# Cross-attention, layer norm, top-2 mixture of experts and shared gated feed-forward

A Trainium2 kernel in raw Bass, and a series of changes to it. Each change is traced through the code, then its result is given.

Five engine programs run side by side and are ordered only by semaphores. The first part follows `ORDER`: for each of four groups of 512 tokens it computes attention, the residual and the layer norm, interleaved with the shared feed-forward, and then chooses two experts per token. Weighted rows are scattered by indirect DMA into `xs_dram`, sorted by expert into 39 slots of 128 rows. A second pipeline takes one slot per tile: sp loads `xin`, PE transposes and multiplies with the owner's weights, ACT copies `xinT` and applies Silu, DVE adds biases, copies `h1T` and multiplies, and sp stores `y`, with the buffers of a tile in one of three slots. The last part gathers each token's two rows from `ys_dram`, adds them to `x` and stores the output.

## The inputs

The reference program's inputs, by name, type and shape:

~~~text
x: float32 [2, 1024, 256]
ctx_1024: float32 [2, 154, 256]
mask_BxSxS2_bk0: bool [2, 1024, 154]
L0_xattn_W_attn: float32 [256, 512]
L0_ffn_gate_w: float32 [8, 256]
L0_ffn_w1: float32 [8, 256, 256]
L0_ffn_b1: float32 [8, 256]
L0_ffn_w2: float32 [8, 256, 256]
L0_ffn_b2: float32 [8, 256]
L0_ffn_w3: float32 [8, 256, 256]
L0_ffn_b3: float32 [8, 256]
L0_ffn_sw1: float32 [512, 256]
L0_ffn_sw2: float32 [512, 256]
L0_ffn_sw3: float32 [256, 512]
~~~

## The kernel

This version passes the check below.

~~~python
import numpy as np
import concourse.bass as bass
from concourse import mybir
from contextlib import ExitStack
F32 = mybir.dt.float32
BF16 = mybir.dt.bfloat16
I32 = mybir.dt.int32
U8 = mybir.dt.uint8
U32 = mybir.dt.uint32
ALU = mybir.AluOpType
ACT = mybir.ActivationFunctionType
AX = mybir.AxisListType
B, S, KEYS, D = 2, 1024, 154, 256
H, E, TOP, I = 256, 8, 2, 512
P = 128
KD = D // P
TILES = B * S // P
G = 4
GROUPS = TILES // G
GT = G * P
IC = I // P
SLOTS = TOP * TILES + E - 1
U = 3
assert SLOTS % U == 0
XR = 8
GR = 4
EPS = 1e-5
FAR = -1e30
ORDER = [("qk", 0), ("pt", 0), ("pv", 0), ("ht", 0)]
ORDER += [("qk", 1), ("s", 0, 0), ("pt", 1), ("s", 0, 1), ("pv", 1), ("s", 0, 2), ("ht", 1)]
ORDER += [("qk", 2), ("s", 0, 3), ("pt", 2), ("zo", 0), ("pv", 2), ("s", 1, 0), ("ht", 2)]
ORDER += [("qk", 3), ("s", 1, 1), ("pt", 3), ("s", 1, 2), ("pv", 3), ("s", 1, 3), ("ht", 3)]
ORDER += [("choose",), ("zo", 1), ("place",)]
ORDER += [("xs", 0), ("s", 2, 0), ("xs", 1), ("s", 2, 1), ("xs", 2), ("s", 2, 2), ("xs", 3), ("s", 2, 3)]
ORDER += [("xs", 4), ("zo", 2), ("xs", 5), ("xs", 6), ("xs", 7)]
ORDER += [("s", 3, 0), ("s", 3, 1), ("s", 3, 2), ("s", 3, 3), ("zo", 3)]
def build(nc, x_in, xt_in, ctx_in, mask_in, wa_in, wb_in, gate_in, w13_in, b13_in, w2_in, b2_in,
          sw1_in, sw2_in, sw3_in, out, xs_dram, ys_dram):
    stack = ExitStack()
    with stack:
        def sb(name, shape, dt=F32):
            return stack.enter_context(nc.sbuf_tensor(name, shape, dt))
        def ps(name, shape, dt=F32):
            return stack.enter_context(nc.psum_tensor(name, shape, dt))
        def sem(name):
            return stack.enter_context(nc.semaphore(name))
        ident = sb("ident", [P, P])
        before = sb("before", [P, P], BF16)
        ones = sb("ones", [P, P], BF16)
        expert8 = sb("expert8", [P, E])
        slot_no = sb("slot_no", [1, SLOTS])
        half = sb("half", [P, G])
        zeros = sb("zeros", [P, D])
        w13 = sb("w13", [P, E, KD, 2 * H])
        w2 = sb("w2", [P, E, KD, D])
        sw1 = sb("sw1", [P, KD, I])
        sw2 = sb("sw2", [P, KD, I])
        sw3 = sb("sw3", [P, IC, D])
        b13 = sb("b13", [P, E, 2 * H])
        b2 = sb("b2", [P, E, D])
        gate = sb("gate", [P, KD, E])
        waT = sb("waT", [P, KD, D])
        wb = sb("wb", [P, KD, D])
        wbT = sb("wbT", [P, KD, D])
        def views(name, sizes, arena=None):
            n = sum(int(np.prod(shape)) for shape in sizes.values())
            arena = arena if arena is not None else sb(name, [P, n])
            found, at = {}, 0
            for key, shape in sizes.items():
                size = int(np.prod(shape))
                ap = arena[:, at:at + size]
                if len(shape) > 1:
                    names = "abcd"[:len(shape)]
                    ap = ap.rearrange(f"p ({' '.join(names)}) -> p {' '.join(names)}", **dict(zip(names, shape)))
                found[key] = ap
                at += size
            return arena, found
        arena, early = views("arena", {
            "ctx": (B, 2, D), "ctxc": (B, 2, D), "ctxT": (B, KD, 2 * P), "ctxcT": (B, KD, 2 * P), "ew": (B, 2, D),
            "xT": (KD, 2, GT), "masked": (G, KEYS), "expd": (G, KEYS), "prob": (G, 2 * P), "probT": (2, GT)})
        _, late = views("arena", {
            "xs": (XR, D), "xin": (U, D), "xinT": (U, KD, P), "u13": (U, 2 * H), "h1": (U, H), "h1T": (U, KD, P),
            "x2": (U, D), "y": (U, D), "yg": (GR, TOP, D)}, arena)
        ctx, ctxc, ctxT, ctxcT, ew = (early[k] for k in ("ctx", "ctxc", "ctxT", "ctxcT", "ew"))
        xT, masked, expd, prob, probT = (early[k] for k in ("xT", "masked", "expd", "prob", "probT"))
        xs, xin, xinT, u13, h1, h1T, x2, y, yg = late.values()
        x = sb("x", [P, TILES, D])
        mask = sb("mask", [P, TILES, KEYS], U8)
        h = sb("h", [P, TILES, D])
        hT = sb("hT", [P, GROUPS, KD, GT])
        bstat = sb("bstat", [P, 6])
        wstat = sb("wstat", [P, 6, 6])
        wmean = sb("wmean", [P, 6, 2])
        stat = sb("stat", [P, G, 6])
        mean = sb("mean", [P, 2, G, 2])
        vare = sb("vare", [P, 2, G])
        rstd = sb("rstd", [P, 2, G])
        top = sb("top", [P, G])
        nbias = sb("nbias", [P, G])
        total = sb("total", [P, G])
        scaled = sb("scaled", [P, G])
        rinv = sb("rinv", [P, G])
        gated = sb("gated", [P, 2, GT])
        hz = sb("hz", [P, IC, GT])
        logit = sb("logit", [P, TILES, E])
        best = sb("best", [P, TOP, TILES])
        equal = sb("equal", [P, TILES, E])
        number = sb("number", [P, TILES])
        chosen = sb("chosen", [P, TOP, TILES, E])
        rest = sb("rest", [P, TILES, E])
        expl = sb("expl", [P, TILES, E])
        part = sb("part", [P, TILES, E])
        weight = sb("weight", [P, TOP, TILES])
        lsum = sb("lsum", [P, TILES])
        either = sb("either", [P, TILES + 1, E], BF16)
        count = sb("count", [P, E], I32)
        ntile = sb("ntile", [P, E], I32)
        cum = sb("cum", [P, 4, E // 2 + E])
        base = sb("base", [P, E])
        spot = sb("spot", [P, TILES, E])
        place = sb("place", [P, TOP, TILES])
        place_i = sb("place_i", [P, TOP, TILES], U32)
        ended = sb("ended", [1, SLOTS, E])
        owner_f = sb("owner_f", [1, SLOTS])
        owner = sb("owner", [1, SLOTS], I32)
        pA = ps("pA", [P, G, D])
        pT = ps("pT", [P, 2, 512])
        pZ = ps("pZ", [P, 2, 512])
        pO = ps("pO", [P, G, D])
        pU = [pA[:, 0:2, :].rearrange("p a b -> p (a b)"), pA[:, 2:4, :].rearrange("p a b -> p (a b)"), pT[:, 0, :]]
        pXT = pT[:, 1, 0:KD * P]
        pHT = pZ[:, 0, 0:KD * P]
        p2 = [pZ[:, 1, 0:D], pO[:, 0, :], pO[:, 2, :]]
        s_const = sem("s_const")
        s_sel = sem("s_sel")
        s_x = [sem(f"s_xload{g}") for g in range(GROUPS)]
        s_xT = [sem(f"s_xT{g}") for g in range(2)]
        s_ctx = sem("s_ctx")
        s_ctx0 = sem("s_ctx0")
        s_wa = sem("s_wa")
        s_mask = sem("s_mask")
        s_gate = sem("s_gate")
        s_sw = sem("s_sw")
        s_we = sem("s_we")
        s_fill = sem("s_fill")
        s_center = sem("s_center")
        s_prepT = sem("s_prepT")
        s_prepE = sem("s_prepE")
        s_ewT = sem("s_ewT")
        s_ew = sem("s_ew")
        s_var = sem("s_var")
        s_eps = sem("s_eps")
        s_rstd = sem("s_rstd")
        s_qk = sem("s_qk")
        s_masked = sem("s_masked")
        s_nbias = sem("s_nbias")
        s_exp = sem("s_exp")
        s_prob = sem("s_prob")
        s_pt = sem("s_pt")
        s_ptA = sem("s_ptA")
        s_ptD = sem("s_ptD")
        s_pv = sem("s_pv")
        s_x1 = sem("s_x1")
        s_h = sem("s_h")
        s_ht = sem("s_ht")
        s_hTa = sem("s_hTa")
        s_hTd = sem("s_hTd")
        s_lg = sem("s_lg")
        s_logit = sem("s_logit")
        s_z1 = sem("s_z1")
        s_z2 = sem("s_z2")
        s_gated = sem("s_gated")
        s_hz = sem("s_hz")
        s_zo = sem("s_zo")
        s_zadd = sem("s_zadd")
        s_lmax = sem("s_lmax")
        s_expl = sem("s_expl")
        s_either = sem("s_either")
        s_rank = sem("s_rank")
        s_owner = sem("s_owner")
        s_xs = sem("s_xs")
        s_scat = [sem(f"s_scat{i}") for i in range(XR)]
        s_xin = [sem(f"s_xin{i}") for i in range(U)]
        s_xinP = sem("s_xinP")
        s_xinT = sem("s_xinT")
        s_u = sem("s_u")
        s_u13 = sem("s_u13")
        s_h1 = sem("s_h1")
        s_h1P = sem("s_h1P")
        s_h1T = sem("s_h1T")
        s_p2 = sem("s_p2")
        s_x2 = sem("s_x2")
        s_y = sem("s_y")
        s_yout = [sem(f"s_yout{i}") for i in range(U)]
        s_yg = [sem(f"s_yg{i}") for i in range(GR)]
        s_sum = sem("s_sum")
        s_out = sem("s_out")
        s_dve = sem("s_dve")
        xT_v = xt_in.rearrange("(k p) n -> p k n", p=P)
        x_v = x_in.rearrange("(t p) d -> p t d", p=P)
        xs_v = xs_dram.rearrange("(j p) d -> j p d", p=P)
        ys_v = ys_dram.rearrange("(j p) d -> j p d", p=P)
        out_v = out.rearrange("(t p) d -> t p d", p=P)
        block = stack.enter_context(nc.Block())
        @block.sync
        def _(sp):
            def load_group(g):
                if g >= 2:
                    sp.wait_ge(s_pv, g - 1)
                sp.dma_start(xT[:, :, g % 2, :], xT_v[:, :, g * GT:(g + 1) * GT]).then_inc(s_xT[g % 2], 16)
                sp.dma_start(x[:, g * G:(g + 1) * G, :], x_v[:, g * G:(g + 1) * G, :]).then_inc(s_x[g], 16)
            sp.wait_ge(s_ctx0, 1)
            sp.dma_start(ctx[:, :, 0, :], ctx_in[:, 0:P, :].rearrange("b p d -> p b d")).then_inc(s_ctx, 16)
            sp.dma_start(ctx[0:KEYS - P, :, 1, :], ctx_in[:, P:KEYS, :].rearrange("b p d -> p b d")).then_inc(s_ctx, 16)
            load_group(0)
            sp.dma_start(mask[:], mask_in).then_inc(s_mask, 16)
            sp.dma_start(gate[:], gate_in).then_inc(s_gate, 16)
            load_group(1)
            sp.dma_start(sw1[:], sw1_in).then_inc(s_sw, 16)
            sp.dma_start(sw2[:], sw2_in).then_inc(s_sw, 16)
            sp.dma_start(sw3[:], sw3_in).then_inc(s_sw, 16)
            load_group(2)
            load_group(3)
            sp.wait_ge(s_const, 1)
            sp.dma_start(xs_dram.rearrange("(j p) d -> p j d", p=P),
                         zeros[:].rearrange("p (o d) -> p o d", o=1).to_broadcast([P, SLOTS, D])).then_inc(s_fill, 16)
            sp.dma_start(w13[:], w13_in).then_inc(s_we, 16)
            sp.dma_start(w2[:], w2_in).then_inc(s_we, 16)
            sp.dma_start(b13[:], b13_in.to_broadcast([P, E, 2 * H])).then_inc(s_we, 16)
            sp.dma_start(b2[:], b2_in.to_broadcast([P, E, D])).then_inc(s_we, 16)
            for i in range(XR):
                sp.wait_ge(s_scat[i], 16 * (TOP * TILES // XR))
            def load(j, s):
                sp.dma_start(xin[:, s, :], xs_v[j]).then_inc(s_xin[s], 16)
            def store(j, s):
                sp.wait_ge(s_y, j + 1)
                sp.dma_start(ys_v[j], y[:, s, :]).then_inc(s_yout[s], 16)
            for j in range(U):
                load(j, j)
            def tile(j, s, first=False, last=False):
                if not last:
                    sp.wait_ge(s_xinP, j + 1)
                    load(j + U, s)
                if not (first and s < 2):
                    store(j - 2, (s + 1) % U)
            for s in range(U):
                tile(s, s, first=True)
            with sp.Fori(1, SLOTS // U - 1) as n:
                for s in range(U):
                    tile(n * U + s, s)
            for s in range(U):
                tile(SLOTS - U + s, s, last=True)
            store(SLOTS - 2, U - 2)
            store(SLOTS - 1, U - 1)
            for t in range(TILES):
                sp.wait_ge(s_sum, t + 1)
                sp.dma_start(out_v[t], x[:, t, :]).then_inc(s_out, 16)
            sp.wait_ge(s_out, 16 * TILES)
        @block.gpsimd
        def _(pool):
            nc.gpsimd.memset(ctx[:], 0.0).then_inc(s_ctx0, 1)
            nc.gpsimd.memset(ident[:], 0.0).then_inc(s_sel, 1)
            nc.gpsimd.memset(ones[:], 1.0).then_inc(s_sel, 1)
            nc.gpsimd.memset(half[:], -0.5).then_inc(s_sel, 1)
            nc.gpsimd.memset(prob[:], 0.0).then_inc(s_sel, 1)
            nc.gpsimd.memset(either[:], 0.0).then_inc(s_sel, 1)
            nc.gpsimd.memset(cum[:], 0.0).then_inc(s_sel, 1)
            nc.gpsimd.iota(expert8[:], pattern=[[1, E]], base=-E, channel_multiplier=0,
                           allow_small_or_imprecise_dtypes=True).then_inc(s_sel, 1)
            nc.gpsimd.iota(slot_no[:], pattern=[[1, SLOTS]], base=0, channel_multiplier=0,
                           allow_small_or_imprecise_dtypes=True).then_inc(s_sel, 1)
            pool.wait_ge(s_sel, 8)
            nc.gpsimd.affine_select(out=ident[:], in_=ident[:], compare_op=ALU.not_equal, fill=1.0, base=0,
                                    pattern=[[-1, P]], channel_multiplier=1).then_inc(s_sel, 1)
            nc.gpsimd.affine_select(out=before[:], in_=ones[:], compare_op=ALU.is_gt, fill=0.0, base=0,
                                    pattern=[[1, P]], channel_multiplier=-1).then_inc(s_sel, 1)
            nc.gpsimd.memset(zeros[:], 0.0).then_inc(s_const, 1)
            for stage in ORDER:
                if stage[0] in ("qk", "pv"):
                    n = 2 * stage[1] + (stage[0] == "pv")
                    if n == 0:
                        pool.wait_ge(s_sel, 10)
                    pool.wait_ge(s_var, n + 1)
                    nc.gpsimd.tensor_tensor(rstd[:, n % 2, :], vare[:, n % 2, :], half[:], ALU.pow).then_inc(s_rstd, 1)
            pool.wait_ge(s_fill, 16)
            for n in range(TOP * TILES):
                t, k = n // TOP, n % TOP
                pool.wait_ge(s_xs, n + 1)
                nc.gpsimd.indirect_dma_start(
                    out=xs_dram, out_offset=bass.IndirectOffsetOnAxis(ap=place_i[:, k, t:t + 1], axis=0),
                    in_=xs[:, n % XR, :], in_offset=None).then_inc(s_scat[n % XR], 16)
            for s in range(U):
                pool.wait_ge(s_yout[s], 16 * (SLOTS // U))
            for t in range(TILES):
                if t >= GR:
                    pool.wait_ge(s_sum, t - GR + 1)
                for k in range(TOP):
                    nc.gpsimd.indirect_dma_start(
                        out=yg[:, t % GR, k, :], out_offset=None, in_=ys_dram,
                        in_offset=bass.IndirectOffsetOnAxis(ap=place_i[:, k, t:t + 1], axis=0)
                    ).then_inc(s_yg[t % GR], 16)
        @block.scalar
        def _(act):
            act.dma_start(waT[:], wa_in).then_inc(s_wa, 16)
            act.dma_start(wb[:], wb_in).then_inc(s_wa, 16)
            for n, (dst, bank) in enumerate([(ctxT[:, 0], 0), (ctxT[:, 1], 1), (ctxcT[:, 0], 0), (ctxcT[:, 1], 1), (wbT[:], 0)]):
                act.wait_ge(s_prepT, n + 1)
                nc.scalar.activation(dst.rearrange("p k n -> p (k n)"), pT[:, bank, :], ACT.Copy).then_inc(s_prepE, 1)
            for b in range(B):
                act.wait_ge(s_ewT, b + 1)
                nc.scalar.activation(ew[:, b].rearrange("p k n -> p (k n)"), pZ[:, b, :], ACT.Copy).then_inc(s_ew, 1)
            n_s = 0
            for stage in ORDER:
                name, g = stage[0], stage[1] if len(stage) > 1 else None
                if name == "qk":
                    act.wait_ge(s_nbias, g + 1)
                    if g:
                        act.wait_ge(s_prob, g)
                    for i in range(G):
                        nc.scalar.activation(expd[:, i, :], masked[:, i, :], ACT.Exp, bias=nbias[:, i:i + 1],
                                             scale=rstd[:, 0, i:i + 1], accum_out=total[:, i:i + 1]).then_inc(s_exp, 1)
                if name == "pt":
                    act.wait_ge(s_pt, g + 1)
                    if g:
                        act.wait_ge(s_pv, g)
                    nc.scalar.activation(probT[:, 0, :], pT[:, 0, :], ACT.Copy).then_inc(s_ptA, 1)
                if name == "ht":
                    act.wait_ge(s_ht, g + 1)
                    nc.scalar.activation(hT[:, g, 0, :], pT[:, 0, :], ACT.Copy).then_inc(s_hTa, 1)
                if name == "s":
                    act.wait_ge(s_z1, n_s + 1)
                    if n_s >= 2:
                        act.wait_ge(s_hz, n_s - 1)
                    nc.scalar.activation(gated[:, n_s % 2, :], pZ[:, 0, :], ACT.Silu).then_inc(s_gated, 1)
                    n_s += 1
                if name == "choose":
                    act.wait_ge(s_lmax, 1)
                    nc.scalar.activation(expl[:], part[:], ACT.Exp).then_inc(s_expl, 1)
            def xin_copy(j, s):
                act.wait_ge(s_xinP, j + 1)
                nc.scalar.activation(xinT[:, s].rearrange("p k n -> p (k n)"), pXT, ACT.Copy).then_inc(s_xinT, 1)
            xin_copy(0, 0)
            xin_copy(1, 1)
            def tile(j, s, more):
                if more:
                    xin_copy(j + 2, (s + 2) % U)
                act.wait_ge(s_u13, j + 1)
                nc.scalar.activation(h1[:, s, :], u13[:, s, 0:H], ACT.Silu).then_inc(s_h1, 1)
            with act.Fori(0, SLOTS // U - 1) as n:
                for s in range(U):
                    tile(n * U + s, s, True)
            for s in range(U):
                tile(SLOTS - U + s, s, s < U - 2)
        @block.tensor
        def _(pe):
            pe.wait_ge(s_sel, 10)
            pe.wait_ge(s_ctx, 32)
            def turn(dst, src):
                return nc.tensor.transpose(dst, src, ident[:])
            for n, (src, bank) in enumerate([(ctx[:, 0], 0), (ctx[:, 1], 1), (ctxc[:, 0], 0), (ctxc[:, 1], 1), (wb, 0)]):
                if n >= 2:
                    pe.wait_ge(s_prepE, n - 1)
                    pe.wait_ge(s_center, min(n - 1, 3))
                for k in range(KD):
                    for c in range(2):
                        last = turn(pT[:, bank, (2 * k + c) * P:(2 * k + c + 1) * P], src[:, c, k * P:(k + 1) * P])
                last.then_inc(s_prepT, 1)
            pe.wait_ge(s_wa, 32)
            for b in range(B):
                for c in range(2):
                    for k in range(KD):
                        last = nc.tensor.matmul(pZ[:, b, c * D:(c + 1) * D], ctxT[:, b, k, c * P:(c + 1) * P], waT[:, k, :],
                                                start=(k == 0), stop=(k == KD - 1))
                last.then_inc(s_ewT, 1)
            pe.wait_ge(s_prepE, 5)
            pe.wait_ge(s_ew, 2)
            n_s = n_z = 0
            for stage in ORDER:
                name, g = stage[0], stage[1] if len(stage) > 1 else None
                b = g // (GROUPS // B) if g is not None else None
                if name == "qk":
                    pe.wait_ge(s_xT[g % 2], 16 * (g // 2 + 1))
                    if g:
                        pe.wait_ge(s_x1, g)
                    for i in range(G):
                        for k in range(KD):
                            last = nc.tensor.matmul(pA[:, i, 0:KEYS], xT[:, k, g % 2, i * P:(i + 1) * P],
                                                    ctxcT[:, b, k, 0:KEYS], start=(k == 0), stop=(k == KD - 1))
                    last.then_inc(s_qk, 1)
                if name == "pt":
                    pe.wait_ge(s_prob, g + 1)
                    if g:
                        pe.wait_ge(s_logit, g)
                    for c in range(2):
                        for i in range(G):
                            last = turn(pT[:, c, i * P:(i + 1) * P], prob[:, i, c * P:(c + 1) * P])
                    last.then_inc(s_pt, 1)
                if name == "pv":
                    pe.wait_ge(s_ptA, g + 1)
                    pe.wait_ge(s_ptD, g + 1)
                    for i in range(G):
                        cols = slice(i * P, (i + 1) * P)
                        for k in range(KD):
                            nc.tensor.matmul(pA[:, i, :], xT[:, k, g % 2, cols], wbT[:, k, :], start=(k == 0), stop=False)
                        for c in range(2):
                            last = nc.tensor.matmul(pA[:, i, :], probT[:, c, cols], ew[:, b, c, :], start=False, stop=(c == 1))
                    last.then_inc(s_pv, 1)
                if name == "ht":
                    pe.wait_ge(s_h, g + 1)
                    for k in range(KD):
                        for i in range(G):
                            last = turn(pT[:, k, i * P:(i + 1) * P], h[:, g * G + i, k * P:(k + 1) * P])
                    last.then_inc(s_ht, 1)
                    pe.wait_ge(s_hTa, g + 1)
                    pe.wait_ge(s_hTd, g + 1)
                    if g == 0:
                        pe.wait_ge(s_gate, 16)
                    for i in range(G):
                        for k in range(KD):
                            last = nc.tensor.matmul(pT[:, 0, i * E:(i + 1) * E], hT[:, g, k, i * P:(i + 1) * P], gate[:, k, :],
                                                    start=(k == 0), stop=(k == KD - 1))
                    last.then_inc(s_lg, 1)
                if name == "s":
                    c = stage[2]
                    if n_s == 0:
                        pe.wait_ge(s_sw, 48)
                    else:
                        pe.wait_ge(s_gated, n_s)
                    for k in range(KD):
                        last = nc.tensor.matmul(pZ[:, 0, :], sw1[:, k, c * P:(c + 1) * P], hT[:, g, k, :],
                                                start=(k == 0), stop=(k == KD - 1))
                    last.then_inc(s_z1, 1)
                    if n_s:
                        pe.wait_ge(s_hz, n_s)
                    for k in range(KD):
                        last = nc.tensor.matmul(pZ[:, 1, :], sw2[:, k, c * P:(c + 1) * P], hT[:, g, k, :],
                                                start=(k == 0), stop=(k == KD - 1))
                    last.then_inc(s_z2, 1)
                    n_s += 1
                if name == "zo":
                    pe.wait_ge(s_hz, n_s)
                    if n_z:
                        pe.wait_ge(s_zadd, n_z)
                    for i in range(G):
                        for c in range(IC):
                            last = nc.tensor.matmul(pO[:, i, :], hz[:, c, i * P:(i + 1) * P], sw3[:, c, :],
                                                    start=(c == 0), stop=(c == IC - 1))
                    last.then_inc(s_zo, 1)
                    n_z += 1
                if name == "place":
                    pe.wait_ge(s_either, 1)
                    cols = (TILES + 1) * E
                    nc.tensor.matmul(pT[:, 0, 0:cols], before[:], either[:].rearrange("p t e -> p (t e)"), start=True, stop=False)
                    for d in range(1, TILES + 1):
                        last = nc.tensor.matmul(pT[:, 0, d * E:cols], ones[:],
                                                either[:, 0:TILES + 1 - d, :].rearrange("p t e -> p (t e)"),
                                                start=False, stop=(d == TILES))
                    last.then_inc(s_rank, 1)
            pe.wait_ge(s_we, 64)
            pe.wait_ge(s_owner, 1)
            pe.wait_ge(s_zadd, GROUPS)
            def owner_of(j):
                return pe.value_load(owner[0:1, bass.ds(j, 1)], min_val=0, max_val=E - 1)
            def turn_in(j, s, n):
                pe.wait_ge(s_xin[s], n)
                if not isinstance(j, int) or j > 0:
                    pe.wait_ge(s_xinT, j)
                for k in range(KD):
                    last = turn(pXT[:, k * P:(k + 1) * P], xin[:, s, k * P:(k + 1) * P])
                last.then_inc(s_xinP, 1)
            def inner(j, s, old):
                e = owner_of(j)
                pe.wait_ge(s_xinT, j + 1)
                if old:
                    pe.wait_ge(s_u13, j + 1 - U)
                for k in range(KD):
                    last = nc.tensor.matmul(pU[s], xinT[:, s, k, :], w13[:, bass.ds(e, 1), k, :], start=(k == 0), stop=(k == KD - 1))
                last.then_inc(s_u, 1)
            def turn_h1(j, s, old):
                pe.wait_ge(s_h1, j + 1)
                if old:
                    pe.wait_ge(s_h1T, j)
                for k in range(KD):
                    last = turn(pHT[:, k * P:(k + 1) * P], h1[:, s, k * P:(k + 1) * P])
                last.then_inc(s_h1P, 1)
            def outer(j, s, old):
                e = owner_of(j)
                pe.wait_ge(s_h1T, j + 1)
                if old:
                    pe.wait_ge(s_x2, j + 2 - U)
                for k in range(KD):
                    last = nc.tensor.matmul(p2[s], h1T[:, s, k, :], w2[:, bass.ds(e, 1), k, :], start=(k == 0), stop=(k == KD - 1))
                last.then_inc(s_p2, 1)
            turn_in(0, 0, 16)
            turn_in(1, 1, 16)
            def tile(j, s, n, first=False, last=False):
                inner(j, s, not first)
                if not (first and s == 0):
                    turn_h1(j - 1, (s + 2) % U, not (first and s == 1))
                if not (last and s >= 1):
                    turn_in(j + 2, (s + 2) % U, 16 * (n + 1 + (s + 2) // U))
                if not (first and s < 2):
                    outer(j - 2, (s + 1) % U, not first)
            for s in range(U):
                tile(s, s, 0, first=True)
            with pe.Fori(1, SLOTS // U - 1) as n:
                for s in range(U):
                    tile(n * U + s, s, n)
            for s in range(U):
                tile(SLOTS - U + s, s, SLOTS // U - 1, last=True)
            turn_h1(SLOTS - 1, U - 1, True)
            outer(SLOTS - 2, U - 2, True)
            outer(SLOTS - 1, U - 1, True)
        @block.vector
        def _(dve):
            chain = [0]
            def link(ins):
                chain[0] += 1
                ins.then_inc(s_dve, 1)
                dve.wait_ge(s_dve, chain[0])
            V = nc.vector
            dve.wait_ge(s_ctx, 32)
            for n in range(4):
                link(V.bn_stats(wstat[:, n, :], ctx[:, n // 2, n % 2, :]))
            for n in range(4):
                link(V.bn_aggr(wmean[:, n, :], wstat[:, n, :]))
            for n in range(4):
                ins = V.tensor_scalar(ctxc[:, n // 2, n % 2, :], ctx[:, n // 2, n % 2, :], wmean[:, n, 0:1], None, ALU.subtract)
                if n % 2:
                    ins.then_inc(s_center, 1)
            dve.wait_ge(s_wa, 32)
            for n in range(KD):
                link(V.bn_stats(wstat[:, 4 + n, :], wb[:, n, :]))
            for n in range(KD):
                link(V.bn_aggr(wmean[:, 4 + n, :], wstat[:, 4 + n, :]))
            for n in range(KD):
                ins = V.tensor_scalar(wb[:, n, :], wb[:, n, :], wmean[:, 4 + n, 0:1], None, ALU.subtract)
            ins.then_inc(s_center, 1)
            dve.wait_ge(s_sel, 10)
            def variances(g, which):
                for i in range(G):
                    ins = V.bn_stats(stat[:, i, :], x[:, g * G + i, :])
                link(ins)
                for i in range(G):
                    ins = V.bn_aggr(mean[:, which, i, :], stat[:, i, :])
                link(ins)
                V.tensor_scalar(vare[:, which, :], mean[:, which, :, 1], EPS, None, ALU.add).then_inc(s_var, 1)
            n_s = n_z = n_x = 0
            for stage in ORDER:
                name, g = stage[0], stage[1] if len(stage) > 1 else None
                if name == "qk":
                    dve.wait_ge(s_x[g], 16)
                    variances(g, 0)
                    dve.wait_ge(s_qk, g + 1)
                    if g == 0:
                        dve.wait_ge(s_mask, 16)
                    else:
                        dve.wait_ge(s_exp, G * g)
                    link(V.scalar_tensor_tensor(masked[:], mask[:, g * G:(g + 1) * G, :], FAR, pA[:, :, 0:KEYS], ALU.mult, ALU.add))
                    link(V.tensor_reduce(top[:], masked[:], AX.X, ALU.max))
                    dve.wait_ge(s_rstd, 2 * g + 1)
                    V.scalar_tensor_tensor(nbias[:], top[:], -1.0, rstd[:, 0, :], ALU.mult, ALU.mult).then_inc(s_nbias, 1)
                    dve.wait_ge(s_exp, G * (g + 1))
                    link(V.tensor_tensor(scaled[:], total[:], rstd[:, 0, :], ALU.mult))
                    link(V.reciprocal(rinv[:], scaled[:]))
                    if g:
                        dve.wait_ge(s_pt, g)
                    for i in range(G):
                        ins = V.tensor_scalar(prob[:, i, 0:KEYS], expd[:, i, :], rinv[:, i:i + 1], None, ALU.mult)
                    ins.then_inc(s_prob, 1)
                if name == "pt":
                    dve.wait_ge(s_pt, g + 1)
                    if g:
                        dve.wait_ge(s_pv, g)
                    V.tensor_copy(probT[:, 1, :], pT[:, 1, :]).then_inc(s_ptD, 1)
                if name == "pv":
                    dve.wait_ge(s_pv, g + 1)
                    for i in range(G):
                        t = g * G + i
                        ins = V.scalar_tensor_tensor(x[:, t, :], pA[:, i, :], rstd[:, 0, i:i + 1], x[:, t, :], ALU.mult, ALU.add)
                    ins.then_inc(s_x1, 1)
                    dve.wait_ge(s_x1, g + 1)
                    variances(g, 1)
                    dve.wait_ge(s_rstd, 2 * g + 2)
                    for i in range(G):
                        t = g * G + i
                        ins = V.tensor_scalar(h[:, t, :], x[:, t, :], mean[:, 1, i, 0:1], rstd[:, 1, i:i + 1], ALU.subtract, ALU.mult)
                    ins.then_inc(s_h, 1)
                if name == "ht":
                    dve.wait_ge(s_ht, g + 1)
                    V.tensor_copy(hT[:, g, 1, :], pT[:, 1, :]).then_inc(s_hTd, 1)
                    dve.wait_ge(s_lg, g + 1)
                    V.tensor_copy(logit[:, g * G:(g + 1) * G, :].rearrange("p t e -> p (t e)"), pT[:, 0, 0:G * E]).then_inc(s_logit, 1)
                if name == "s":
                    c = stage[2]
                    dve.wait_ge(s_z2, n_s + 1)
                    dve.wait_ge(s_gated, n_s + 1)
                    if c == 0 and n_z:
                        dve.wait_ge(s_zo, n_z)
                    V.tensor_tensor(hz[:, c, :], gated[:, n_s % 2, :], pZ[:, 1, :], ALU.mult).then_inc(s_hz, 1)
                    n_s += 1
                if name == "zo":
                    dve.wait_ge(s_zo, n_z + 1)
                    for i in range(0, G, 2):
                        t = g * G + i
                        ins = V.tensor_tensor(x[:, t:t + 2, :], pO[:, i:i + 2, :], x[:, t:t + 2, :], ALU.add)
                    ins.then_inc(s_zadd, 1)
                    n_z += 1
                if name == "choose":
                    def spread(ap):
                        return ap.rearrange("p (t o) -> p t o", o=1).to_broadcast([P, TILES, E])
                    numbers = expert8[:].rearrange("p (o e) -> p o e", o=1).to_broadcast([P, TILES, E])
                    def pick(k, src):
                        link(V.tensor_reduce(best[:, k, :], src, AX.X, ALU.max))
                        link(V.tensor_tensor(equal[:], src, spread(best[:, k, :]), ALU.is_equal))
                        link(V.tensor_tensor(equal[:], equal[:], numbers, ALU.mult))
                        link(V.tensor_reduce(number[:], equal[:], AX.X, ALU.min))
                        link(V.tensor_tensor(chosen[:, k], numbers, spread(number[:]), ALU.is_equal))
                    dve.wait_ge(s_logit, GROUPS)
                    pick(0, logit[:])
                    link(V.scalar_tensor_tensor(rest[:], chosen[:, 0], FAR, logit[:], ALU.mult, ALU.add))
                    pick(1, rest[:])
                    V.tensor_tensor(either[:, 0:TILES, :], chosen[:, 0], chosen[:, 1], ALU.add).then_inc(s_either, 1)
                    V.tensor_tensor(part[:], logit[:], spread(best[:, 0, :]), ALU.subtract).then_inc(s_lmax, 1)
                    dve.wait_ge(s_expl, 1)
                    link(V.tensor_reduce(lsum[:], expl[:], AX.X, ALU.add))
                    link(V.reciprocal(weight[:, 0, :], lsum[:]))
                    link(V.tensor_tensor(rest[:], expl[:], chosen[:, 1], ALU.mult))
                    link(V.tensor_reduce(lsum[:], rest[:], AX.X, ALU.add))
                    link(V.tensor_tensor(weight[:, 1, :], lsum[:], weight[:, 0, :], ALU.mult))
                if name == "place":
                    dve.wait_ge(s_rank, 1)
                    ranks = pT[:, 0, 0:TILES * E].rearrange("p (t e) -> p t e", e=E)
                    link(V.tensor_scalar(count[:], pT[:, 0, TILES * E:(TILES + 1) * E], float(P - 1), None, ALU.add))
                    link(V.tensor_scalar(ntile[:], count[:], P.bit_length() - 1, None, ALU.logical_shift_right))
                    lo = E // 2
                    link(V.tensor_copy(cum[:, 0, lo:], ntile[:]))
                    for n, d in enumerate((1, 2, 4)):
                        link(V.tensor_tensor(cum[:, n + 1, lo:], cum[:, n, lo:], cum[:, n, lo - d:lo - d + E], ALU.add))
                    link(V.tensor_tensor(base[:], cum[:, 3, lo:], cum[:, 0, lo:], ALU.subtract))
                    link(V.scalar_tensor_tensor(spot[:], base[:].rearrange("p (o e) -> p o e", o=1).to_broadcast([P, TILES, E]),
                                                float(P), ranks, ALU.mult, ALU.add))
                    for k in range(TOP):
                        link(V.tensor_tensor(rest[:], spot[:], chosen[:, k], ALU.mult))
                        link(V.tensor_reduce(place[:, k, :], rest[:], AX.X, ALU.add))
                    link(V.tensor_copy(place_i[:], place[:]))
                    link(V.tensor_tensor(ended[:], cum[0:1, 3, lo:].rearrange("p (o e) -> p o e", o=1).to_broadcast([1, SLOTS, E]),
                                         slot_no[:].rearrange("p (j o) -> p j o", o=1).to_broadcast([1, SLOTS, E]), ALU.is_le))
                    link(V.tensor_reduce(owner_f[:], ended[:], AX.X, ALU.add))
                    V.tensor_scalar(owner[:], owner_f[:], float(E - 1), None, ALU.min).then_inc(s_owner, 1)
                if name == "xs":
                    for n in range(4 * g, 4 * g + 4):
                        t, k = n // TOP, n % TOP
                        if n >= XR:
                            dve.wait_ge(s_scat[n % XR], 16 * (n // XR))
                        V.tensor_scalar(xs[:, n % XR, :], h[:, t, :], weight[:, k, t:t + 1], None, ALU.mult).then_inc(s_xs, 1)
            dve.wait_ge(s_we, 64)
            dve.wait_ge(s_owner, 1)
            def owner_of(j):
                return dve.value_load(owner[0:1, bass.ds(j, 1)], min_val=0, max_val=E - 1)
            def add_b13(j, s, old):
                e = owner_of(j)
                dve.wait_ge(s_u, j + 1)
                if old:
                    dve.wait_ge(s_h1, j + 1 - U)
                    dve.wait_ge(s_y, j + 1 - U)
                V.tensor_tensor(u13[:, s, :], pU[s], b13[:, bass.ds(e, 1), :].rearrange("p o n -> p (o n)"), ALU.add).then_inc(s_u13, 1)
            def h1_copy(j, s):
                dve.wait_ge(s_h1P, j + 1)
                V.tensor_copy(h1T[:, s].rearrange("p k n -> p (k n)"), pHT).then_inc(s_h1T, 1)
            def result(j, s, n):
                e = owner_of(j)
                dve.wait_ge(s_p2, j + 1)
                V.tensor_tensor(x2[:, s, :], p2[s], b2[:, bass.ds(e, 1), :].rearrange("p o n -> p (o n)"), ALU.add).then_inc(s_x2, 1)
                if not isinstance(n, int) or n > 0:
                    dve.wait_ge(s_yout[s], 16 * n)
                dve.wait_ge(s_x2, j + 1)
                V.tensor_tensor(y[:, s, :], x2[:, s, :], u13[:, s, H:2 * H], ALU.mult).then_inc(s_y, 1)
            def tile(j, s, n, first=False):
                add_b13(j, s, not first)
                if not (first and s == 0):
                    h1_copy(j - 1, (s + 2) % U)
                if not (first and s < 2):
                    result(j - 2, (s + 1) % U, n if s == 2 else n - 1)
            for s in range(U):
                tile(s, s, 0, first=True)
            with dve.Fori(1, SLOTS // U) as n:
                for s in range(U):
                    tile(n * U + s, s, n)
            h1_copy(SLOTS - 1, U - 1)
            result(SLOTS - 2, U - 2, SLOTS // U - 1)
            result(SLOTS - 1, U - 1, SLOTS // U - 1)
            for t in range(TILES):
                dve.wait_ge(s_yg[t % GR], 16 * TOP * (t // GR + 1))
                link(V.tensor_tensor(x[:, t, :], x[:, t, :], yg[:, t % GR, 0, :], ALU.add))
                V.tensor_tensor(x[:, t, :], x[:, t, :], yg[:, t % GR, 1, :], ALU.add).then_inc(s_sum, 1)
def kernel(x, ctx_1024, mask_BxSxS2_bk0, L0_xattn_W_attn, L0_ffn_gate_w, L0_ffn_w1, L0_ffn_b1, L0_ffn_w2, L0_ffn_b2,
           L0_ffn_w3, L0_ffn_b3, L0_ffn_sw1, L0_ffn_sw2, L0_ffn_sw3):
    import concourse.bacc as bacc
    from concourse.bass_utils import run_bass_kernel_spmd
    def chunks(w):
        w = np.asarray(w)
        w = w.reshape(*w.shape[:-2], w.shape[-2] // P, P, w.shape[-1])
        return np.ascontiguousarray(np.moveaxis(w, -2, 0))
    def T(w):
        return np.swapaxes(np.asarray(w), -1, -2)
    flat = np.asarray(x).reshape(B * S, D)
    arrays = {
        "x": flat,
        "xt": T(flat),
        "ctx": ctx_1024,
        "mask": np.moveaxis(np.asarray(mask_BxSxS2_bk0).reshape(TILES, P, KEYS), 1, 0),
        "wa": chunks(T(L0_xattn_W_attn)[:D]),
        "wb": chunks(np.asarray(L0_xattn_W_attn)[:, D:]),
        "gate": chunks(T(L0_ffn_gate_w)),
        "w13": chunks(np.concatenate([T(L0_ffn_w1), T(L0_ffn_w3)], axis=-1)),
        "b13": np.concatenate([np.asarray(L0_ffn_b1), np.asarray(L0_ffn_b3)], axis=-1)[None],
        "w2": chunks(T(L0_ffn_w2)),
        "b2": np.asarray(L0_ffn_b2)[None],
        "sw1": chunks(T(L0_ffn_sw1)),
        "sw2": chunks(T(L0_ffn_sw2)),
        "sw3": chunks(T(L0_ffn_sw3)),
    }
    nc = bacc.Bacc("TRN2", target_bir_lowering=False, num_devices=1)
    args, given = [], {}
    for name, a in arrays.items():
        a = np.ascontiguousarray(a)
        given[f"in_{name}"] = a
        args.append(nc.dram_tensor(f"in_{name}", a.shape, mybir.dt.from_np(a.dtype), kind="ExternalInput").ap())
    out = nc.dram_tensor("out", (B * S, D), F32, kind="ExternalOutput").ap()
    xs_dram = nc.dram_tensor("xs_sorted", (SLOTS * P, D), F32, kind="Internal").ap()
    ys_dram = nc.dram_tensor("ys_sorted", (SLOTS * P, D), F32, kind="Internal").ap()
    build(nc, *args, out, xs_dram, ys_dram)
    r = run_bass_kernel_spmd(nc, [given], core_ids=[0])
    return r.results[0]["out"].reshape(B, S, D)
~~~

## The check

Each version is built for the chip and then run in the instruction-level simulator with its race detector on. The run must end, and the outputs must be finite and agree with the reference within bounds. A version can fail by a data race (a PSUM bank conflict among them), a semaphore race, a deadlock, NaN or inf, wrong values, a read of memory that it has not written, or a refusal by the build. The simulator fills memory that was never written with NaN and refuses most reads of bytes that still belong to an earlier tile.

## Change 1, to the kernel above

This one passes the check and is taken as given; a later change starts from it.

~~~diff
--- before.py
+++ after.py
@@ -201,6 +201,23 @@
         xs_v = xs_dram.rearrange("(j p) d -> j p d", p=P)
         ys_v = ys_dram.rearrange("(j p) d -> j p d", p=P)
         out_v = out.rearrange("(t p) d -> t p d", p=P)
+        LAST = SLOTS // U - 1
+        def need(engine, semaphore, value):
+            if not isinstance(value, int) or value > 0:
+                engine.wait_ge(semaphore, value)
+        def over_tiles(engine, tile):
+            for n in range(2):
+                for s in range(U):
+                    tile(n * U + s, s, n)
+            with engine.Fori(2, LAST) as n:
+                for s in range(U):
+                    tile(n * U + s, s, n)
+            for s in range(U):
+                tile(LAST * U + s, s, LAST)
+        def is_first(j, lag):
+            return isinstance(j, int) and j < lag
+        def is_last(j, lead):
+            return isinstance(j, int) and j + lead >= SLOTS
         block = stack.enter_context(nc.Block())
         @block.sync
         def _(sp):
~~~

## Change 2, to the kernel above

~~~diff
--- before.py
+++ after.py
@@ -80,7 +80,7 @@
             "xT": (KD, 2, GT), "masked": (G, KEYS), "expd": (G, KEYS), "prob": (G, 2 * P), "probT": (2, GT)})
         _, late = views("arena", {
             "xs": (XR, D), "xin": (U, D), "xinT": (U, KD, P), "u13": (U, 2 * H), "h1": (U, H), "h1T": (U, KD, P),
-            "x2": (U, D), "y": (U, D), "yg": (GR, TOP, D)}, arena)
+            "x2": (D,), "y": (U, D), "yg": (GR, TOP, D)}, arena)
         ctx, ctxc, ctxT, ctxcT, ew = (early[k] for k in ("ctx", "ctxc", "ctxT", "ctxcT", "ew"))
         xT, masked, expd, prob, probT = (early[k] for k in ("xT", "masked", "expd", "prob", "probT"))
         xs, xin, xinT, u13, h1, h1T, x2, y, yg = late.values()
@@ -237,21 +237,16 @@
                 sp.dma_start(ys_v[j], y[:, s, :]).then_inc(s_yout[s], 16)
             for j in range(U):
                 load(j, j)
-            def tile(j, s, first=False, last=False):
-                if not last:
+            def tile(j, s, more):
+                if more:
                     sp.wait_ge(s_xinP, j + 1)
                     load(j + U, s)
-                if not (first and s < 2):
-                    store(j - 2, (s + 1) % U)
+                store(j, s)
+            with sp.Fori(0, SLOTS // U - 1) as n:
+                for s in range(U):
+                    tile(n * U + s, s, True)
             for s in range(U):
-                tile(s, s, first=True)
-            with sp.Fori(1, SLOTS // U - 1) as n:
-                for s in range(U):
-                    tile(n * U + s, s)
-            for s in range(U):
-                tile(SLOTS - U + s, s, last=True)
-            store(SLOTS - 2, U - 2)
-            store(SLOTS - 1, U - 1)
+                tile(SLOTS - U + s, s, False)
             for t in range(TILES):
                 sp.wait_ge(s_sum, t + 1)
                 sp.dma_start(out_v[t], x[:, t, :]).then_inc(s_out, 16)
@@ -469,10 +464,10 @@
                     last = turn(pXT[:, k * P:(k + 1) * P], xin[:, s, k * P:(k + 1) * P])
                 last.then_inc(s_xinP, 1)
             def inner(j, s, old):
-                e = owner_of(j)
                 pe.wait_ge(s_xinT, j + 1)
                 if old:
                     pe.wait_ge(s_u13, j + 1 - U)
+                e = owner_of(j)
                 for k in range(KD):
                     last = nc.tensor.matmul(pU[s], xinT[:, s, k, :], w13[:, bass.ds(e, 1), k, :], start=(k == 0), stop=(k == KD - 1))
                 last.then_inc(s_u, 1)
@@ -484,10 +479,10 @@
                     last = turn(pHT[:, k * P:(k + 1) * P], h1[:, s, k * P:(k + 1) * P])
                 last.then_inc(s_h1P, 1)
             def outer(j, s, old):
-                e = owner_of(j)
                 pe.wait_ge(s_h1T, j + 1)
                 if old:
                     pe.wait_ge(s_x2, j + 2 - U)
+                e = owner_of(j)
                 for k in range(KD):
                     last = nc.tensor.matmul(p2[s], h1T[:, s, k, :], w2[:, bass.ds(e, 1), k, :], start=(k == 0), stop=(k == KD - 1))
                 last.then_inc(s_p2, 1)
@@ -659,23 +654,23 @@
             def owner_of(j):
                 return dve.value_load(owner[0:1, bass.ds(j, 1)], min_val=0, max_val=E - 1)
             def add_b13(j, s, old):
-                e = owner_of(j)
                 dve.wait_ge(s_u, j + 1)
                 if old:
                     dve.wait_ge(s_h1, j + 1 - U)
                     dve.wait_ge(s_y, j + 1 - U)
+                e = owner_of(j)
                 V.tensor_tensor(u13[:, s, :], pU[s], b13[:, bass.ds(e, 1), :].rearrange("p o n -> p (o n)"), ALU.add).then_inc(s_u13, 1)
             def h1_copy(j, s):
                 dve.wait_ge(s_h1P, j + 1)
                 V.tensor_copy(h1T[:, s].rearrange("p k n -> p (k n)"), pHT).then_inc(s_h1T, 1)
             def result(j, s, n):
+                dve.wait_ge(s_p2, j + 1)
                 e = owner_of(j)
-                dve.wait_ge(s_p2, j + 1)
-                V.tensor_tensor(x2[:, s, :], p2[s], b2[:, bass.ds(e, 1), :].rearrange("p o n -> p (o n)"), ALU.add).then_inc(s_x2, 1)
+                V.tensor_tensor(x2[:], p2[s], b2[:, bass.ds(e, 1), :].rearrange("p o n -> p (o n)"), ALU.add).then_inc(s_x2, 1)
                 if not isinstance(n, int) or n > 0:
                     dve.wait_ge(s_yout[s], 16 * n)
                 dve.wait_ge(s_x2, j + 1)
-                V.tensor_tensor(y[:, s, :], x2[:, s, :], u13[:, s, H:2 * H], ALU.mult).then_inc(s_y, 1)
+                V.tensor_tensor(y[:, s, :], x2[:], u13[:, s, H:2 * H], ALU.mult).then_inc(s_y, 1)
             def tile(j, s, n, first=False):
                 add_b13(j, s, not first)
                 if not (first and s == 0):
~~~

The change gives `x2` one slot, has sp's `tile` store tile j right after loading tile j + U, and moves `owner_of` behind the waits. Two things are to be checked: whether each write of `x2` in `result` follows the previous multiply's read, and whether the `s_y` that `store(j, s)` awaits can arrive without a load that sp issues later.

DVE's `tile(j, s, n)` calls `add_b13` before `result`. From tile 3 on, `dve.wait_ge(s_y, j + 1 - U)` there awaits the multiply of tile j - 3, and only then does `result(j - 2, ...)` write `x2`, so in the loop each write follows the previous read. After the loop no `add_b13` runs: `result(SLOTS - 2, ...)` writes `x2` with no wait on tile 36's multiply. That is a risk of its own, but it lies behind all 39 `tile` calls.

sp loads tiles 0, 1 and 2. Its `tile(0, 0, True)` then waits for `s_xinP` at 1, issues `load(3, 0)` and waits in `store(0, 0)` for `s_y` at 1. That increment comes from `result(0, 0, 0)`, which waits for `s_p2` at 1 from PE's `outer(0, 0, ...)`. PE's tile 2 calls `turn_in(4, 1, 32)` before that `outer`.

`s_xin[1]` holds 16 from `load(1, 1)`. The other 16 belong to `load(4, 1)`, which sp issues in its tile 1, behind the `s_y` wait. sp waits for DVE, DVE for PE and PE for sp, on the very first store.

Verdict: it deadlocks.

Result: the version deadlocked.

~~~text
DeadlockException: Deadlock detected!
simulate(): machine quiescent with 7 timeline(s) still parked — deadlock:
  Core 0: SP waits for DVE, DVE waits for PE, PE waits for SP.
  The program has branches, so an instruction said to be still to come may never run.
  Core 0: SP is stuck at I-2452 (FusedRegOps, just before kernel.py:237): s_y (Sem172) is 0 and must be >= 1. DVE I-2159 (TensorTensor, kernel.py:673) would add 1, but comes 5 instructions after I-2143, where DVE is stuck; 5 more instructions would add to it.
  Core 0: DVE is stuck at I-2143 (TensorLoad, kernel.py:655): s_p2 (Sem170) is 0 and must be >= 1. PE I-1182 (Matmult, kernel.py:487) would add 1, but comes 9 instructions after I-1156, where PE is stuck; 8 more instructions would add to it.
[cut]
~~~

## Change 3, to the kernel above

~~~diff
--- before.py
+++ after.py
@@ -80,7 +80,7 @@
             "xT": (KD, 2, GT), "masked": (G, KEYS), "expd": (G, KEYS), "prob": (G, 2 * P), "probT": (2, GT)})
         _, late = views("arena", {
             "xs": (XR, D), "xin": (U, D), "xinT": (U, KD, P), "u13": (U, 2 * H), "h1": (U, H), "h1T": (U, KD, P),
-            "x2": (U, D), "y": (U, D), "yg": (GR, TOP, D)}, arena)
+            "x2": (D,), "y": (U, D), "yg": (GR, TOP, D)}, arena)
         ctx, ctxc, ctxT, ctxcT, ew = (early[k] for k in ("ctx", "ctxc", "ctxT", "ctxcT", "ew"))
         xT, masked, expd, prob, probT = (early[k] for k in ("xT", "masked", "expd", "prob", "probT"))
         xs, xin, xinT, u13, h1, h1T, x2, y, yg = late.values()
@@ -237,21 +237,16 @@
                 sp.dma_start(ys_v[j], y[:, s, :]).then_inc(s_yout[s], 16)
             for j in range(U):
                 load(j, j)
-            def tile(j, s, first=False, last=False):
-                if not last:
+            def tile(j, s, more):
+                if more:
                     sp.wait_ge(s_xinP, j + 1)
                     load(j + U, s)
-                if not (first and s < 2):
-                    store(j - 2, (s + 1) % U)
+                store(j, s)
+            with sp.Fori(0, SLOTS // U - 1) as n:
+                for s in range(U):
+                    tile(n * U + s, s, True)
             for s in range(U):
-                tile(s, s, first=True)
-            with sp.Fori(1, SLOTS // U - 1) as n:
-                for s in range(U):
-                    tile(n * U + s, s)
-            for s in range(U):
-                tile(SLOTS - U + s, s, last=True)
-            store(SLOTS - 2, U - 2)
-            store(SLOTS - 1, U - 1)
+                tile(SLOTS - U + s, s, False)
             for t in range(TILES):
                 sp.wait_ge(s_sum, t + 1)
                 sp.dma_start(out_v[t], x[:, t, :]).then_inc(s_out, 16)
@@ -469,10 +464,10 @@
                     last = turn(pXT[:, k * P:(k + 1) * P], xin[:, s, k * P:(k + 1) * P])
                 last.then_inc(s_xinP, 1)
             def inner(j, s, old):
-                e = owner_of(j)
                 pe.wait_ge(s_xinT, j + 1)
                 if old:
                     pe.wait_ge(s_u13, j + 1 - U)
+                e = owner_of(j)
                 for k in range(KD):
                     last = nc.tensor.matmul(pU[s], xinT[:, s, k, :], w13[:, bass.ds(e, 1), k, :], start=(k == 0), stop=(k == KD - 1))
                 last.then_inc(s_u, 1)
@@ -484,10 +479,10 @@
                     last = turn(pHT[:, k * P:(k + 1) * P], h1[:, s, k * P:(k + 1) * P])
                 last.then_inc(s_h1P, 1)
             def outer(j, s, old):
-                e = owner_of(j)
                 pe.wait_ge(s_h1T, j + 1)
                 if old:
-                    pe.wait_ge(s_x2, j + 2 - U)
+                    pe.wait_ge(s_x2, j + 1 - U)
+                e = owner_of(j)
                 for k in range(KD):
                     last = nc.tensor.matmul(p2[s], h1T[:, s, k, :], w2[:, bass.ds(e, 1), k, :], start=(k == 0), stop=(k == KD - 1))
                 last.then_inc(s_p2, 1)
@@ -659,23 +654,23 @@
             def owner_of(j):
                 return dve.value_load(owner[0:1, bass.ds(j, 1)], min_val=0, max_val=E - 1)
             def add_b13(j, s, old):
-                e = owner_of(j)
                 dve.wait_ge(s_u, j + 1)
                 if old:
                     dve.wait_ge(s_h1, j + 1 - U)
                     dve.wait_ge(s_y, j + 1 - U)
+                e = owner_of(j)
                 V.tensor_tensor(u13[:, s, :], pU[s], b13[:, bass.ds(e, 1), :].rearrange("p o n -> p (o n)"), ALU.add).then_inc(s_u13, 1)
             def h1_copy(j, s):
                 dve.wait_ge(s_h1P, j + 1)
                 V.tensor_copy(h1T[:, s].rearrange("p k n -> p (k n)"), pHT).then_inc(s_h1T, 1)
             def result(j, s, n):
+                dve.wait_ge(s_p2, j + 1)
                 e = owner_of(j)
-                dve.wait_ge(s_p2, j + 1)
-                V.tensor_tensor(x2[:, s, :], p2[s], b2[:, bass.ds(e, 1), :].rearrange("p o n -> p (o n)"), ALU.add).then_inc(s_x2, 1)
+                V.tensor_tensor(x2[:], p2[s], b2[:, bass.ds(e, 1), :].rearrange("p o n -> p (o n)"), ALU.add).then_inc(s_x2, 1)
                 if not isinstance(n, int) or n > 0:
                     dve.wait_ge(s_yout[s], 16 * n)
                 dve.wait_ge(s_x2, j + 1)
-                V.tensor_tensor(y[:, s, :], x2[:, s, :], u13[:, s, H:2 * H], ALU.mult).then_inc(s_y, 1)
+                V.tensor_tensor(y[:, s, :], x2[:], u13[:, s, H:2 * H], ALU.mult).then_inc(s_y, 1)
             def tile(j, s, n, first=False):
                 add_b13(j, s, not first)
                 if not (first and s == 0):
~~~

The change gives `x2` one slot, stores tile j in the sp `tile` that loads j + U, moves `owner_of` behind the waits, and lowers `outer`'s `s_x2` threshold by one. Two things are to be checked: whether PE can reach `outer(j)` using only loads sp issues before `store(j, s)`, and whether `s_x2` at `j + 1 - U` covers the last read of `p2[s]`.

PE's `tile(j, s, n)` calls `turn_in(j + 2, ...)` before `outer(j - 2, ...)`, so `outer(j)` stands behind the transposes of tile j + 4. The new sp `tile(j, s, more)` has issued loads only up to j + U, which is j + 3, when it waits for `s_y` in `store(j, s)`. At j = 0 it has issued loads 0 to 3 and needs `s_y` at 1. DVE's `result(0, 0, 0)` would give it, but waits for `s_p2` at 1. PE reaches `outer(0, 0, ...)` only past `turn_in(4, 1, 32)`, where `s_xin[1]` holds the 16 of `load(1, 1)`; `load(4, 1)` follows the store in sp's program. The three engines wait in a circle.

The addition in `result(j - 3)` is the last reader of `p2[s]` before `outer(j)`, and it raises `s_x2` to j - 2. The threshold `j + 1 - U` is that same count, so the bank is covered.

A second risk is the single `x2`: after the loop, `result(SLOTS - 2, ...)` writes it with no wait on tile 36's multiply. The circle closes at tile 0, long before.

Verdict: it deadlocks.

Result: the version deadlocked.

~~~text
DeadlockException: Deadlock detected!
simulate(): machine quiescent with 7 timeline(s) still parked — deadlock:
  Core 0: SP waits for DVE, DVE waits for PE, PE waits for SP.
  The program has branches, so an instruction said to be still to come may never run.
  Core 0: SP is stuck at I-2454 (FusedRegOps, just before kernel.py:237): s_y (Sem172) is 0 and must be >= 1. DVE I-2161 (TensorTensor, kernel.py:673) would add 1, but comes 5 instructions after I-2145, where DVE is stuck; 5 more instructions would add to it.
  Core 0: DVE is stuck at I-2145 (TensorLoad, kernel.py:655): s_p2 (Sem170) is 0 and must be >= 1. PE I-1182 (Matmult, kernel.py:487) would add 1, but comes 9 instructions after I-1156, where PE is stuck; 8 more instructions would add to it.
[cut]
~~~

## Change 4, on top of change 1

~~~diff
--- before.py
+++ after.py
@@ -358,16 +358,12 @@
                 nc.scalar.activation(xinT[:, s].rearrange("p k n -> p (k n)"), pXT, ACT.Copy).then_inc(s_xinT, 1)
             xin_copy(0, 0)
             xin_copy(1, 1)
-            def tile(j, s, more):
-                if more:
+            def tile(j, s, n):
+                if not is_last(j, 2):
                     xin_copy(j + 2, (s + 2) % U)
                 act.wait_ge(s_u13, j + 1)
                 nc.scalar.activation(h1[:, s, :], u13[:, s, 0:H], ACT.Silu).then_inc(s_h1, 1)
-            with act.Fori(0, SLOTS // U - 1) as n:
-                for s in range(U):
-                    tile(n * U + s, s, True)
-            for s in range(U):
-                tile(SLOTS - U + s, s, s < U - 2)
+            over_tiles(act, tile)
         @block.tensor
         def _(pe):
             pe.wait_ge(s_sel, 10)
@@ -479,55 +475,45 @@
             def owner_of(j):
                 return pe.value_load(owner[0:1, bass.ds(j, 1)], min_val=0, max_val=E - 1)
             def turn_in(j, s, n):
-                pe.wait_ge(s_xin[s], n)
-                if not isinstance(j, int) or j > 0:
-                    pe.wait_ge(s_xinT, j)
+                pe.wait_ge(s_xin[s], 16 * (n + 1))
+                need(pe, s_xinT, j)
                 for k in range(KD):
                     last = turn(pXT[:, k * P:(k + 1) * P], xin[:, s, k * P:(k + 1) * P])
                 last.then_inc(s_xinP, 1)
-            def inner(j, s, old):
+            def inner(j, s):
                 e = owner_of(j)
                 pe.wait_ge(s_xinT, j + 1)
-                if old:
-                    pe.wait_ge(s_u13, j + 1 - U)
+                need(pe, s_u13, j + 1 - U)
                 for k in range(KD):
                     last = nc.tensor.matmul(pU[s], xinT[:, s, k, :], w13[:, bass.ds(e, 1), k, :], start=(k == 0), stop=(k == KD - 1))
                 last.then_inc(s_u, 1)
-            def turn_h1(j, s, old):
+            def turn_h1(j, s):
                 pe.wait_ge(s_h1, j + 1)
-                if old:
-                    pe.wait_ge(s_h1T, j)
+                need(pe, s_h1T, j)
                 for k in range(KD):
                     last = turn(pHT[:, k * P:(k + 1) * P], h1[:, s, k * P:(k + 1) * P])
                 last.then_inc(s_h1P, 1)
-            def outer(j, s, old):
+            def outer(j, s):
                 e = owner_of(j)
                 pe.wait_ge(s_h1T, j + 1)
-                if old:
-                    pe.wait_ge(s_x2, j + 2 - U)
+                need(pe, s_x2, j + 1 - U)
                 for k in range(KD):
                     last = nc.tensor.matmul(p2[s], h1T[:, s, k, :], w2[:, bass.ds(e, 1), k, :], start=(k == 0), stop=(k == KD - 1))
                 last.then_inc(s_p2, 1)
-            turn_in(0, 0, 16)
-            turn_in(1, 1, 16)
-            def tile(j, s, n, first=False, last=False):
-                inner(j, s, not first)
-                if not (first and s == 0):
-                    turn_h1(j - 1, (s + 2) % U, not (first and s == 1))
-                if not (last and s >= 1):
-                    turn_in(j + 2, (s + 2) % U, 16 * (n + 1 + (s + 2) // U))
-                if not (first and s < 2):
-                    outer(j - 2, (s + 1) % U, not first)
-            for s in range(U):
-                tile(s, s, 0, first=True)
-            with pe.Fori(1, SLOTS // U - 1) as n:
-                for s in range(U):
-                    tile(n * U + s, s, n)
-            for s in range(U):
-                tile(SLOTS - U + s, s, SLOTS // U - 1, last=True)
-            turn_h1(SLOTS - 1, U - 1, True)
-            outer(SLOTS - 2, U - 2, True)
-            outer(SLOTS - 1, U - 1, True)
+            turn_in(0, 0, 0)
+            turn_in(1, 1, 0)
+            def tile(j, s, n):
+                inner(j, s)
+                if not is_first(j, 1):
+                    turn_h1(j - 1, (s + 2) % U)
+                if not is_last(j, 2):
+                    turn_in(j + 2, (s + 2) % U, n + (s + 2) // U)
+                if not is_first(j, 2):
+                    outer(j - 2, (s + 1) % U)
+            over_tiles(pe, tile)
+            turn_h1(SLOTS - 1, U - 1)
+            outer(SLOTS - 2, U - 2)
+            outer(SLOTS - 1, U - 1)
         @block.vector
         def _(dve):
             chain = [0]
@@ -675,12 +661,11 @@
             dve.wait_ge(s_owner, 1)
             def owner_of(j):
                 return dve.value_load(owner[0:1, bass.ds(j, 1)], min_val=0, max_val=E - 1)
-            def add_b13(j, s, old):
+            def add_b13(j, s):
                 e = owner_of(j)
                 dve.wait_ge(s_u, j + 1)
-                if old:
-                    dve.wait_ge(s_h1, j + 1 - U)
-                    dve.wait_ge(s_y, j + 1 - U)
+                need(dve, s_h1, j + 1 - U)
+                need(dve, s_y, j + 1 - U)
                 V.tensor_tensor(u13[:, s, :], pU[s], b13[:, bass.ds(e, 1), :].rearrange("p o n -> p (o n)"), ALU.add).then_inc(s_u13, 1)
             def h1_copy(j, s):
                 dve.wait_ge(s_h1P, j + 1)
@@ -689,24 +674,19 @@
                 e = owner_of(j)
                 dve.wait_ge(s_p2, j + 1)
                 V.tensor_tensor(x2[:, s, :], p2[s], b2[:, bass.ds(e, 1), :].rearrange("p o n -> p (o n)"), ALU.add).then_inc(s_x2, 1)
-                if not isinstance(n, int) or n > 0:
-                    dve.wait_ge(s_yout[s], 16 * n)
+                need(dve, s_yout[s], 16 * n)
                 dve.wait_ge(s_x2, j + 1)
                 V.tensor_tensor(y[:, s, :], x2[:, s, :], u13[:, s, H:2 * H], ALU.mult).then_inc(s_y, 1)
-            def tile(j, s, n, first=False):
-                add_b13(j, s, not first)
-                if not (first and s == 0):
+            def tile(j, s, n):
+                add_b13(j, s)
+                if not is_first(j, 1):
                     h1_copy(j - 1, (s + 2) % U)
-                if not (first and s < 2):
+                if not is_first(j, 2):
                     result(j - 2, (s + 1) % U, n if s == 2 else n - 1)
-            for s in range(U):
-                tile(s, s, 0, first=True)
-            with dve.Fori(1, SLOTS // U) as n:
-                for s in range(U):
-                    tile(n * U + s, s, n)
+            over_tiles(dve, tile)
             h1_copy(SLOTS - 1, U - 1)
-            result(SLOTS - 2, U - 2, SLOTS // U - 1)
-            result(SLOTS - 1, U - 1, SLOTS // U - 1)
+            result(SLOTS - 2, U - 2, LAST)
+            result(SLOTS - 1, U - 1, LAST)
             for t in range(TILES):
                 dve.wait_ge(s_yg[t % GR], 16 * TOP * (t // GR + 1))
                 link(V.tensor_tensor(x[:, t, :], x[:, t, :], yg[:, t % GR, 0, :], ALU.add))
~~~

The change moves the act, PE and DVE tile loops onto `over_tiles`, replaces their flags with `need`, `is_first` and `is_last`, and lowers `outer`'s `s_x2` threshold by one. Two things are to be checked: whether `s_x2` at `j + 1 - U` covers the last read of `p2[s]`, and whether the guards keep every required wait and stage in the peeled tiles.

The slots of `p2` are `pZ[:, 1, 0:D]`, `pO[:, 0, :]` and `pO[:, 2, :]`; with 512 fp32 columns to a bank they lie in three banks. In the tile pipeline only the addition in `result` reads them, and it carries the `s_x2` increment. Before `outer(j)` the last reader of `p2[s]` is tile j - 3, which raises `s_x2` to j - 2, exactly `j + 1 - U`. The Trainium skill's PSUM page counts a collision per bank and quadrant, so PE may write this bank while DVE reads the banks of tiles j - 2 and j - 1.

`LAST` is 12. `over_tiles` gives integer j for tiles 0 to 5 and 36 to 38, and runs 6 to 35 in `Fori`, where `need` always waits; the lowest `s_x2` threshold there is 2, for `outer(4)`. On integers `need` drops only values of 0 or less, where no earlier tile used the slot.

`is_last(j, 2)` stops `xin_copy` and `turn_in` at j = 37, after tile 38 is served. `turn_in` waits for `n + (s + 2) // U` plus one loads, the round of tile j + 2. `is_first` skips only tiles below 0, and the tails finish 37 and 38.

Verdict: it passes the check.

Result: the version passed the check.

## Change 5, to the kernel above

~~~diff
--- before.py
+++ after.py
@@ -80,7 +80,7 @@
             "xT": (KD, 2, GT), "masked": (G, KEYS), "expd": (G, KEYS), "prob": (G, 2 * P), "probT": (2, GT)})
         _, late = views("arena", {
             "xs": (XR, D), "xin": (U, D), "xinT": (U, KD, P), "u13": (U, 2 * H), "h1": (U, H), "h1T": (U, KD, P),
-            "x2": (U, D), "y": (U, D), "yg": (GR, TOP, D)}, arena)
+            "x2": (D,), "y": (U, D), "yg": (GR, TOP, D)}, arena)
         ctx, ctxc, ctxT, ctxcT, ew = (early[k] for k in ("ctx", "ctxc", "ctxT", "ctxcT", "ew"))
         xT, masked, expd, prob, probT = (early[k] for k in ("xT", "masked", "expd", "prob", "probT"))
         xs, xin, xinT, u13, h1, h1T, x2, y, yg = late.values()
@@ -237,21 +237,16 @@
                 sp.dma_start(ys_v[j], y[:, s, :]).then_inc(s_yout[s], 16)
             for j in range(U):
                 load(j, j)
-            def tile(j, s, first=False, last=False):
-                if not last:
+            def tile(j, s, more):
+                if more:
                     sp.wait_ge(s_xinP, j + 1)
                     load(j + U, s)
-                if not (first and s < 2):
-                    store(j - 2, (s + 1) % U)
+                store(j, s)
+            with sp.Fori(0, SLOTS // U - 1) as n:
+                for s in range(U):
+                    tile(n * U + s, s, True)
             for s in range(U):
-                tile(s, s, first=True)
-            with sp.Fori(1, SLOTS // U - 1) as n:
-                for s in range(U):
-                    tile(n * U + s, s)
-            for s in range(U):
-                tile(SLOTS - U + s, s, last=True)
-            store(SLOTS - 2, U - 2)
-            store(SLOTS - 1, U - 1)
+                tile(SLOTS - U + s, s, False)
             for t in range(TILES):
                 sp.wait_ge(s_sum, t + 1)
                 sp.dma_start(out_v[t], x[:, t, :]).then_inc(s_out, 16)
@@ -671,11 +666,11 @@
             def result(j, s, n):
                 e = owner_of(j)
                 dve.wait_ge(s_p2, j + 1)
-                V.tensor_tensor(x2[:, s, :], p2[s], b2[:, bass.ds(e, 1), :].rearrange("p o n -> p (o n)"), ALU.add).then_inc(s_x2, 1)
+                V.tensor_tensor(x2[:], p2[s], b2[:, bass.ds(e, 1), :].rearrange("p o n -> p (o n)"), ALU.add).then_inc(s_x2, 1)
                 if not isinstance(n, int) or n > 0:
                     dve.wait_ge(s_yout[s], 16 * n)
                 dve.wait_ge(s_x2, j + 1)
-                V.tensor_tensor(y[:, s, :], x2[:, s, :], u13[:, s, H:2 * H], ALU.mult).then_inc(s_y, 1)
+                V.tensor_tensor(y[:, s, :], x2[:], u13[:, s, H:2 * H], ALU.mult).then_inc(s_y, 1)
             def tile(j, s, n, first=False):
                 add_b13(j, s, not first)
                 if not (first and s == 0):
~~~

The change gives `x2` a single slot and has sp's `tile` store tile j directly after loading tile j + U, where it stored tile j - 2. Two things are to be checked: whether sp's wait on `s_y` in `store(j, s)` can be met with only the loads already issued, and whether `result` overwrites `x2` only after the preceding multiply has read it.

`store(j, s)` opens with `sp.wait_ge(s_y, j + 1)`, and the new `tile(0, 0, True)` reaches it with loads 0 to 3 issued. `s_y` rises to 1 in DVE's `result(0, 0, 0)`, after `dve.wait_ge(s_p2, j + 1)` sees 1. PE raises `s_p2` in `outer(0, 0, ...)`, the final call of its tile 2, and the call before it is `turn_in(4, 1, 32)`. That call waits for 32 on `s_xin[1]`. `load(1, 1)` supplied 16, and `load(4, 1)` would supply the rest, but it belongs to sp's tile 1, which begins only once `store(0, 0)` has passed its wait. So sp waits for DVE, DVE waits for PE, and PE waits for sp.

In the DVE loop the write of `x2` by `result(j - 2, ...)` stands behind `add_b13(j, ...)`, whose `s_y` wait at `j + 1 - U` covers the multiply of tile j - 3. The two `result` calls after the loop have no `add_b13` in front of them, so no semaphore orders tile 37's write behind tile 36's multiply, a second risk. The circle closes at tile 0, so that write is never issued.

Verdict: it deadlocks.

Result: the version deadlocked.

~~~text
DeadlockException: Deadlock detected!
simulate(): machine quiescent with 7 timeline(s) still parked — deadlock:
  Core 0: SP waits for DVE, DVE waits for PE, PE waits for SP.
  The program has branches, so an instruction said to be still to come may never run.
  Core 0: SP is stuck at I-2452 (FusedRegOps, just before kernel.py:237): s_y (Sem172) is 0 and must be >= 1. DVE I-2159 (TensorTensor, kernel.py:673) would add 1, but comes 2 instructions after I-2526, where DVE is stuck; 5 more instructions would add to it.
  Core 0: DVE is stuck at I-2526 (FusedRegOps, just before kernel.py:669): s_p2 (Sem170) is 0 and must be >= 1. PE I-1182 (Matmult, kernel.py:487) would add 1, but comes 9 instructions after I-1156, where PE is stuck; 8 more instructions would add to it.
[cut]
~~~
